# A change to a kernel

A Trainium2 kernel in raw Bass. Each change is traced through the code before it is run; then its result is given, and at the end why.

## The inputs

From the reference program:

~~~python
kernel_name = 'mk_metaformer_d2_conv_nchw128_r2_36a2cf'
~~~

The reference program's inputs, by name, type and shape:

~~~text
x: float32 [4, 64, 128, 128]
L0_conv_s_ll: float32 [64]
L0_conv_s_lh: float32 [64]
L0_conv_s_hl: float32 [64]
L0_conv_s_hh: float32 [64]
L0_conv_w1: float32 [64, 256]
L0_conv_b1: float32 [64]
L0_conv_w2: float32 [256, 64]
L0_conv_b2: float32 [256]
L0_ffn_gate_w: float32 [32, 64]
L0_ffn_gate_b: float32 [32]
L0_ffn_weight1: float32 [32, 65, 256]
L0_ffn_weight2: float32 [32, 257, 64]
L1_conv_w_ud: float32 [64, 64, 9]
L1_conv_w_du: float32 [64, 64, 9]
L1_conv_w_lr: float32 [64, 64, 9]
L1_conv_w_rl: float32 [64, 64, 9]
L1_ffn_router_w: float32 [64, 8]
L1_ffn_router_b: float32 [8]
L1_ffn_expert_w: float32 [8, 64, 64]
L1_ffn_expert_b: float32 [8, 64]
~~~

## The kernel

This version passes the check below. Parts that the changes do not touch are left out, as marked.

~~~python
import numpy as np
import concourse.bass as bass
from concourse import mybir
from contextlib import ExitStack
F32 = mybir.dt.float32
F32R = mybir.dt.float32r
BF16 = mybir.dt.bfloat16
U32 = mybir.dt.uint32
ACT = mybir.ActivationFunctionType
ALU = mybir.AluOpType
AXX = mybir.AxisListType.X
P = 128
B, C, H, W = 4, 64, 128, 128
HP, WP = H // 2, W // 2
JR = 4
N = JR * W
# ... lines 17 to 19 left out
TOK = HP * W
E0, HID, K0 = 32, 256, 8
# ... lines 22 to 24 left out
TAPS = 9
ND = 5
PAD = 8
# ... lines 28 to 33 left out
def wait(engine, sem, count):
    if not isinstance(count, int) or count > 0:
        engine.wait_ge(sem, count)
def settle(engine, sem):
    engine.sem_inc(sem, 1)
def pipelined(engine, step, total, unroll, lag, tail=0, head=1):
# ... lines 40 to 50 left out
class Chain:
    def __init__(self, engine, sem, base=0, count=0):
        self.engine, self.sem, self.base, self.count = engine, sem, base, count
    def __call__(self, instruction):
        self.count += 1
        instruction.then_inc(self.sem, 1)
        self.engine.wait_ge(self.sem, self.base + self.count)
def bcast(ap, axis, count):
    out = ap.unsqueeze(axis)
    shape = list(out.shape)
    shape[axis] = count
    return out.to_broadcast(shape)
class Mem:
# ... lines 64 to 69 left out
    def ps(self, name, shape=(P, 512), dt=F32):
# ... lines 71 to 79 left out
TILES = N // P
TW = P + G2
def load_mixture(sp, g, a):
    def load(dst, src):
        sp.dma_start(dst, src, allow_slow_non_contiguous=True).then_inc(g.mix_loaded, 16)
# ... lines 85 to 90 left out
class Views:
    def __init__(self, tensor, at):
        self.tensor, self.at = tensor, at
    def take(self, *shape, parts=P):
# ... lines 95 to 101 left out
        sizes = {c: s for c, s in zip(names, shape)}
        return v.rearrange(f"p ({' '.join(names)}) -> p {' '.join(names)}", **sizes)
def x_chunk(a, c, t):
    src = a["x"].rearrange("b c (j t) w -> b t c j w", t=2)
    return src[c % B, t][:, c // B * JR:c // B * JR + JR, :]
def setup_block0(nc, g, a):
    with ExitStack() as ctx:
# ... lines 109 to 118 left out
        psT = m.ps("psT")
        psG = m.ps("psG")
        psB = m.ps("psB")
        loaded, ident_ready, const_ready = m.sem("loaded"), m.sem("ident"), m.sem("const")
# ... lines 123 to 129 left out
        with nc.Block() as block:
            @block.sync
            def _(sp):
                def load(dst, src, sem):
                    sp.dma_start(dst, src, allow_slow_non_contiguous=True).then_inc(sem, 16)
# ... lines 135 to 148 left out
            def _(pool):
                pool.memset(g.ident, 0.0).then_inc(ident_ready, 1)
                pool.wait_ge(ident_ready, 1)
                pool.affine_select(out=g.ident, in_=g.ident, compare_op=ALU.not_equal, fill=1.0,
                                   base=0, pattern=[[-1, P]], channel_multiplier=1).then_inc(ident_ready, 1)
            @block.vector
            def _(dve):
# ... lines 156 to 163 left out
                dve.memset(g.E[:, TOK:TOK + PAD], SENTINEL)
                dve.memset(sg[0:C], 1.0)
                dve.memset(sg[C:P], -1.0)
                for q in range(4):
                    part = slice(q * E0, q * E0 + E0)
                    dve.memset(g.hpc[part], float(P * (q % 2)))
                    for p in range(2):
                        dve.memset(g.base[part, p:p + 1], float((2 * p + q // 2) * 2 * TOK + q % 2))
                for i in range(K0):
                    last = dve.memset(g.thr[:, i:i + 1], float(K0 - i))
                link(last)
                dve.wait_ge(ident_ready, 2)
                for q in range(4):
                    dve.tensor_copy(g.swapm[:, q * E0:q * E0 + E0], g.ident[:, (q ^ 1) * E0:(q ^ 1) * E0 + E0])
                for b2 in range(2):
                    dve.tensor_tensor(g.sel64[:, b2 * E0:b2 * E0 + E0],
                                      g.ident[:, 2 * b2 * E0:2 * b2 * E0 + E0],
                                      g.ident[:, (2 * b2 + 1) * E0:(2 * b2 + 2) * E0], ALU.add)
                dve.tensor_copy(g.sele[0:E0], bcast(g.ident[0:E0, 0:E0], 1, 4))
                dve.tensor_tensor(g.Cm[:], g.ident, g.J[:], ALU.subtract).then_inc(const_ready, 1)
                dve.wait_ge(loaded, 16 * NL)
                dve.wait_ge(s_loaded, 16 * NS)
                dve.scalar_tensor_tensor(tmp[:, 0], w2n[:, 1], sg[:], w2n[:, 0], ALU.mult, ALU.add)
                link(dve.scalar_tensor_tensor(tmp[:, 1], w2n[:, 3], sg[:], w2n[:, 2], ALU.mult, ALU.add))
                dve.tensor_tensor(tmp[:, 2], tmp[:, 0], tmp[:, 1], ALU.add)
                link(dve.tensor_tensor(tmp[:, 3], tmp[:, 0], tmp[:, 1], ALU.subtract))
                dve.tensor_scalar(g.b2c[:], tmp[:, 2:4, C], 0.5, None, ALU.mult)
                dve.tensor_scalar(bcomb[:], bcast(tmp[:, 2:4, 0:C], 2, 2), 0.5, None, ALU.mult).then_inc(rec_ready, 1)
# ... lines 192 to 197 left out
                link(dve.tensor_scalar(es[:], es[:], 0.5, None, ALU.mult))
                dve.tensor_tensor(es[:, 1:2], es[:, 1:2], sg[:], ALU.mult)
                link(dve.tensor_tensor(es[:, 3:4], es[:, 3:4], sg[:], ALU.mult))
                T = psT[:, 0:4 * C].rearrange("p (j o) -> p j o", j=4)
                dve.tensor_scalar(tmp[:, 0, 0:C], T[:, 0], es[:, 0:1], None, ALU.mult)
                link(dve.tensor_scalar(tmp[:, 1, 0:C], T[:, 2], es[:, 2:3], None, ALU.mult))
                dve.scalar_tensor_tensor(tmp[:, 2, 0:C], T[:, 1], es[:, 1:2], tmp[:, 0, 0:C], ALU.mult, ALU.add)
                link(dve.scalar_tensor_tensor(tmp[:, 3, 0:C], T[:, 3], es[:, 3:4], tmp[:, 1, 0:C],
                                              ALU.mult, ALU.add))
                dve.tensor_tensor(g.Alow[:, 0], tmp[:, 2, 0:C], tmp[:, 3, 0:C], ALU.add)
                link(dve.tensor_tensor(g.Alow[:, 1], tmp[:, 2, 0:C], tmp[:, 3, 0:C], ALU.subtract))
# ... lines 209 to 213 left out
            def _(act):
# ... lines 215 to 222 left out
                act.activation(es[:], s4[:], ACT.Exp).then_inc(exp_ready, 1)
            @block.tensor
            def _(pe):
                pe.wait_ge(ident_ready, 2)
                pe.wait_ge(loaded, 16 * NL)
                for j in range(4):
                    pe.transpose(psT[:, j * C:j * C + C], w1n[:, j].rearrange("o h c -> o (h c)"), g.ident[0:C, 0:C])
                pe.transpose(psG[:, 0:E0], gwn[:].rearrange("e h c -> e (h c)"), g.ident[0:E0, 0:E0]).then_inc(turned, 1)
                pe.wait_ge(rec_ready, 1)
                for v in range(2):
                    last = pe.transpose(psB[:, v * P:v * P + P], bcomb[:, v].rearrange("p r c -> p (r c)"), g.ident)
# ... lines 234 to 238 left out
def wavelet_mixer(nc, g, a):
    LAG = 5
    PAIRS = CHUNKS // 2
    with ExitStack() as ctx:
        m = Mem(nc, ctx, "wm")
        xc = [m.ps("xc0"), m.ps("xc1")]
        va, rec, tc, tt, lg, tv = (m.ps(n) for n in ("va", "rec", "tc", "tt", "lg", "tv"))
# ... lines 246 to 250 left out
        s.update(zip(("trstd", "glog"), g.scan_sems[1][4:6]))
        exact_ready = m.sem("exact")
        xh, xl = ([m.sb(f"{n}{i}", [P, N], F32R) for i in range(2)] for n in ("xh", "xl"))
        sq_hi, sq_lo, Jr, Cmr = m.sb("sqh", [P, N], F32R), m.sb("sql", [P, N], F32R), g.Jr, m.sb("Cmr", [P, P], F32R)
# ... lines 255 to 261 left out
        with nc.Block() as block:
# ... lines 263 to 302 left out
            def _(pe):
# ... lines 304 to 314 left out
                def low(c):
# ... lines 316 to 319 left out
                    for v in range(2):
                        last = pe.matmul(tv[v * C:v * C + C, 0:N // 2], g.Alow[:, v], nv[:, v], start=True, stop=True)
# ... lines 322 to 339 left out
                def turn(c):
                    wait(pe, s["tcopied"], c)
                    for j in range(JR):
                        last = pe.transpose(tt[:, j * P:j * P + P], buf(c)[:, j * W:j * W + W], g.ident)
                    last.then_inc(s["tturned"], 1)
                def restore(c):
                    wait(pe, s["low_s"], c + 1)
                    wait(pe, s["x1"], c)
                    for v in range(2):
                        last = pe.matmul(rec[:, v * (N // 2):(v + 1) * (N // 2)], g.Brec[:, v], lowS[c % 2],
# ... lines 350 to 367 left out
            def _(act):
# ... lines 369 to 373 left out
                def log_of_variance(c):
                    wait(act, s["var"], c + 1)
                    wait(act, s["normed"], c - 1)
                    act.activation(rr[c % 2], va[:], ACT.Ln, bias=g.eps[:, 0:1]).then_inc(s["lnv"], 1)
                def rstd(c):
                    act.wait_ge(s["lnv"], c + 1)
                    act.activation(rr[c % 2], rr[c % 2], ACT.Exp, scale=-0.5).then_inc(s["rstd"], 1)
                def copy_low(c):
# ... lines 382 to 385 left out
                    act.activation(lowS[c % 2], tv[:, 0:N // 2], ACT.Identity, bias=g.b1[:]).then_inc(s["low_s"], 1)
                def token_rstd(pair):
                    wait(act, s["tvar"], 2 * pair + 2)
                    wait(act, s["glog"], pair)
                    act.activation(trs, tv[:], ACT.Ln, bias=g.eps[:, 1:2]).then_inc(s["tln"], 1)
                    act.wait_ge(s["tln"], pair + 1)
                    act.activation(trs, trs, ACT.Exp, scale=-0.5).then_inc(s["trstd"], 1)
# ... lines 393 to 410 left out
            def _(pool):
                def low_of_square(c):
                    wait(pool, s["high"], c + 1)
                    pool.tensor_tensor(sq_lo[:], sq[c % 2], sq_hi[:].bitcast(F32), ALU.subtract).then_inc(s["parts"], 1)
                def low_of_x(c):
                    wait(pool, s["xhigh"], c + 1)
                    wait(pool, s["centred"], c - 1)
                    pool.tensor_tensor(xl[c % 2][:], buf(c), xh[c % 2][:].bitcast(F32), ALU.subtract
# ... lines 419 to 427 left out
            def _(dve):
# ... lines 429 to 433 left out
                def add_restored(c):
                    wait(dve, s["rec"], c + 1)
                    xv = buf(c).rearrange("p (q v) -> p v q", v=2)
                    for v in range(2):
                        last = dve.scalar_tensor_tensor(xv[:, v], rec[:, v * (N // 2):(v + 1) * (N // 2)],
# ... lines 439 to 444 left out
                def normalise(c):
                    wait(dve, s["rstd"], c + 1)
                    wait(dve, s["low"], c - 1)
                    dve.tensor_tensor(nn[c % 2], xc[c % 2][:], rr[c % 2], ALU.mult).then_inc(s["normed"], 1)
# ... lines 449 to 452 left out
                def scale_logits(pair):
# ... lines 454 to 456 left out
                    at = p * (TOK + PAD) + k * N
                    dve.tensor_tensor(g.E[:, at:at + N], lg[:], trs, ALU.mult).then_inc(s["glog"], 1)
                def block_top(pair):
                    k, p = divmod(pair, B // 2)
                    at = p * (TOK + PAD) + k * N
                    wait(dve, s["glog"], pair + 1)
                    dve.max(out=g.cand[:, p, k * K0:k * K0 + K0], in_=g.E[:, at:at + N])
                for c in range(2):
                    high_of_x(c)
                for c in range(CHUNKS + LAG + 1):
                    if now(c - 3):
                        add_restored(c - 3)
                    if now(c):
                        high_of_square(c)
                    if now(c + 2):
                        high_of_x(c + 2)
                    if now(c - 5) and c % 2 == 0:
                        scale_logits((c - 5) // 2)
                    if c >= 7 and c % 2 == 1:
                        block_top((c - 7) // 2)
                    if now(c - 1):
                        normalise(c - 1)
                    if now(c - 3):
                        copy_tokens(c - 3)
W_NAMES = ("w_ud", "w_du", "w_lr", "w_rl")
def tap_blocks(t, pi):
    Tv = t.rearrange("p (d po c) -> p d po c", d=ND, po=2)
    rows = slice(pi * C, pi * C + C)
    if pi == 0:
        return [(Tv[rows, 0:5, 0, :], 0, 5), (Tv[rows, 1:5, 1, :], 1, 4)]
    return [(Tv[rows, 0:4, 0, :], 1, 4), (Tv[rows, 0:5, 1, :], 0, 5)]
def tap_pieces(t, taps_of):
    for pi in range(2):
        for dst, t0, taps in tap_blocks(t, pi):
            yield dst, taps_of[pi * C:pi * C + C, t0:t0 + 2 * taps - 1:2, :]
def load_taps(sp, g, a, i, wn):
    for h in range(2):
        sp.dma_start(wn[:, h], a[W_NAMES[i]].rearrange("o c t -> o (c t)")).then_inc(g.taps_loaded, 16)
def turn_taps(pe, g, i, wn, unit, out):
    pe.wait_ge(g.taps_loaded, 32 * (i + 1) if i < 2 else 32 * len(W_NAMES))
    wv = wn.rearrange("o h (c t) -> o t (h c)", t=TAPS)
    for t in range(TAPS):
        last = pe.transpose(out[:, t * C:t * C + C], wv[:, t], unit)
    last.then_inc(g.taps_turned, 1)
def copy_taps(dve, g, i, turned, at):
    dst, src = list(tap_pieces(g.T[i][:], turned[:, 0:TAPS * C].rearrange("p (t c) -> p t c", t=TAPS)))[at]
# ... lines 503 to 508 stand in the diff
        v.take(P), v.take(2 * E0), v.take(4, E0), v.take(1), v.take(K0), v.take(2))
    g.small_at = v.at
# ... lines 511 to 517 stand in the diff
        ex = Views(g.X, 0).take(2 * TOK + PAD)
        v = Views(g.X, g.small_at)
        gath, xcg = v.take(2, K0, C), v.take(2, K0, C)
        sqg = gath
        mx, own, oth = v.take(2, 8), v.take(2, 17), v.take(2, 17)
        mg, nb, zt, rz = v.take(2), v.take(2), v.take(2), v.take(2)
        oT = v.take(2, 2, 2, E0)
        v.at -= 4 * K0 * K0
        cmp1, cmp2 = v.take(2, K0, K0), v.take(2, K0, K0)
        cnt, chosen, lst, lst2, wgt = (v.take(2, K0) for _ in range(5))
        jf = v.take(2, K0)
        mean, var, pooled = v.take(2, K0), v.take(2, K0), v.take(2, C)
        rzm = v.take(2, 2)
        hid = g.W1[:, 0:ROUNDS, :]
        hT = g.W1[:, 16:16 + ROUNDS, :].rearrange("p e h -> p (e h)").rearrange(
            "p (t r x) -> p t r x", t=2, r=ROUNDS)
        outS = gath.rearrange("p a k c -> p (a k c)")[:, 0:N]
        idx = m.sb("idx", [P, 2, K0], U32)
        jdx = m.sb("jdx", [P, 2, K0], U32)
        rows = m.sb("rows", [P, 2, K0], U32)
        pT = m.sb("pT", [P, E0, 32])
        warm = m.sb("warm", [P, 1])
        wn, wf = m.sb("wn", [C, 2, C * TAPS]), m.sb("wf", [P, TAPS, C])
        psw, psp, pst, pso = (m.ps(n) for n in ("psw", "psp", "pst", "pso"))
        psh = m.ps("psh", (P, ROUNDS * HID))
        chain, swap_ready, swapped, biased, exped, packed, swapped2, rows_ready, gathered = (
            m.sem(n) for n in ("chain", "swr", "sw", "nb", "exp", "pk", "sw2", "rows", "gath"))
        indexed, vln, vexp, pooled_r, poolT, pT_r, hid_r, hT_r, out_r, oT_r, outT_r, done = (
            m.sem(n) for n in ("mi", "vln", "vexp", "pool", "poolT", "pT", "hid", "hT", "out", "oT", "outT", "dn"))
        hid_s, hid_t, removed, padded_r, shared, mixed, scales_r, out_s = g.setup_sems[2:10]
        taps_copied, taps_lo, cleared = m.sem("tcp"), m.sem("tlo"), m.sem("clr")
        pair_of = [g.E[:, 0:TOK], g.E[:, TOK + PAD:2 * TOK + PAD]]
        rest_of = [g.E[:, 0:TOK + PAD], g.E[:, TOK:2 * TOK + PAD]]
        data_of = [ex[:, 0:TOK], ex[:, TOK + PAD:2 * TOK + PAD]]
        padded = [ex[:, 0:TOK + PAD], ex[:, TOK:2 * TOK + PAD]]
        with nc.Block() as block:
            @block.sync
            def _(sp):
                load_taps(sp, g, a, 0, wn)
                for sem in g.scan_sems[1][4:6] + g.xin[0:B]:
                    sp.sem_clear(sem)
                sp.wait_ge(hid_r, ROUNDS)
                for n in range(2):
                    load_x1(sp, g, n, early_buffer(g, n))
            @block.vector
            def _(dve):
# ... lines 564 to 567 left out
                link(last)
                dve.tensor_copy(mg, mx[:, :, 0]).then_inc(swap_ready, 1)
                dve.wait_ge(swap_ready, 1)
                dve.wait_ge(swapped, 1)
                link(dve.tensor_tensor(mg, psw[:, 0:2], mg, ALU.max))
                link(dve.tensor_scalar(nb, mg, g.gate_b[:], -1.0, ALU.add, ALU.mult))
                dve.tensor_scalar(nb, nb, g.gate_b[:], None, ALU.add).then_inc(biased, 1)
                for p in range(2):
                    dve.max_index(out=idx[:, p], in_max=mx[:, p], in_values=pair_of[p]).then_inc(indexed, 1)
                    dve.wait_ge(indexed, p + 1)
                    dve.tensor_single_scalar(jdx[:, p], idx[:, p], 7, ALU.logical_shift_right)
                    link(dve.tensor_copy(own[:, p, K0:2 * K0], idx[:, p]))
                    dve.tensor_scalar(rows[:, p], own[:, p, K0:2 * K0], 2.0, base[:, p:p + 1],
                                      ALU.mult, ALU.add).then_inc(rows_ready, 1)
                link(dve.tensor_copy(jf, jdx[:]))
                link(dve.scalar_tensor_tensor(jf, jf, float(P), own[:, :, K0:2 * K0], ALU.mult, ALU.add))
                dve.wait_ge(exped, 4)
                dve.tensor_scalar(own[:, :, K0:2 * K0], jf, hpc, None, ALU.add).then_inc(packed, 1)
                dve.wait_ge(packed, 1)
                dve.wait_ge(swapped2, 1)
                link(dve.tensor_copy(oth, psw[:, 64:98].rearrange("p (a b) -> p a b", a=2)))
                shape = [P, 2, K0, K0]
                mine = [own[:, :, i * K0:i * K0 + K0].unsqueeze(3).to_broadcast(shape) for i in range(2)]
                them = [oth[:, :, i * K0:i * K0 + K0].unsqueeze(2).to_broadcast(shape) for i in range(2)]
                dve.tensor_tensor(cmp1, them[0], mine[0], ALU.is_equal)
                link(dve.tensor_tensor(cmp2, them[1], mine[1], ALU.is_lt))
                link(dve.tensor_tensor(cmp1, cmp1, cmp2, ALU.mult))
                link(dve.tensor_tensor(cmp2, them[0], mine[0], ALU.is_gt))
                link(dve.tensor_tensor(cmp1, cmp1, cmp2, ALU.add))
                link(dve.tensor_reduce(cnt, cmp1, AXX, ALU.add))
                dve.tensor_tensor(zt, own[:, :, 16], oth[:, :, 16], ALU.add)
                link(dve.tensor_tensor(chosen, cnt, bcast(thr, 1, 2), ALU.is_lt))
                dve.reciprocal(rz, zt)
                dve.tensor_tensor(lst, chosen, own[:, :, 0:K0], ALU.mult)
                link(dve.tensor_scalar(lst2, chosen, -SENTINEL, SENTINEL, ALU.mult, ALU.add))
                dve.tensor_tensor(wgt, lst, bcast(rz, 2, K0), ALU.mult)
                link(dve.tensor_tensor(lst2, lst2, lst, ALU.add))
                dve.wait_ge(padded_r, 3)
                dve.match_replace(out=rest_of[0], in_to_replace=lst2[:, 0], in_values=padded[0], imm_value=0.0
                                  ).then_inc(removed, 1)
                dve.wait_ge(gathered, 16 * 2 * K0)
                link(dve.tensor_reduce(mean, gath, AXX, ALU.add))
                link(dve.tensor_scalar(mean, mean, 1.0 / C, None, ALU.mult))
                link(dve.tensor_tensor(xcg, gath, bcast(mean, 3, C), ALU.subtract))
# ... lines 612 to 617 stand in the diff
                dve.tensor_reduce(pooled, xcg.rearrange("p a k c -> p a c k"), AXX, ALU.add
                                  ).then_inc(pooled_r, 1)
# ... lines 620 to 641 stand in the diff
                act.wait_ge(cleared, 1)
# ... lines 643 to 648 stand in the diff
                act.activation(var, var, ACT.Exp, scale=-0.5).then_inc(vexp, 1)
                act.activation(warm[:], g.eps[:, 0:1], ACT.Gelu)
                act.wait_ge(padded_r, 3)
                act.wait_ge(poolT, 1)
                act.activation(pT[0:C, :, 0:B], psp[0:C, 0:P].rearrange("p (b e) -> p e b", b=B), ACT.Copy
                               ).then_inc(pT_r, 1)
                for r in range(0, ROUNDS, 2):
                    act.wait_ge(hid_r, r + 2)
                    act.activation(hid[:, r:r + 2], psh[:, r * HID:(r + 2) * HID].rearrange("p (r n) -> p r n", r=2),
                                   ACT.Copy).then_inc(hid_s, 1)
                turned = psh[:].rearrange("p (r t x) -> p t r x", r=ROUNDS, t=2)
                act.wait_ge(hid_t, 1)
                for t in range(2):
                    act.activation(hT[:, t], turned[:, t], ACT.Gelu).then_inc(hT_r, 1)
                act.wait_ge(out_r, 1)
                act.activation(outS, pso[:], ACT.Copy).then_inc(out_s, 1)
                src = psh[0:C, 0:ROUNDS * P].rearrange("c (r j x) -> c r j x", r=ROUNDS, j=GROUPS)[:, :, :, 0:B]
                act.wait_ge(outT_r, 1)
                for h in range(2):
                    last = act.activation(
                        oT[0:C, :, :, h].rearrange("c a b (r j) -> c (a b) r j", r=ROUNDS),
                        src.rearrange("c r j b -> c b r j"), ACT.Copy)
                last.then_inc(oT_r, 1)
                act.wait_ge(scales_r, 1)
                act.wait_ge(outT_r, 2)
                for p in range(2):
                    for h in range(2):
                        last = act.activation(g.D[:, p, h * C:h * C + C], pst[:, p * C:p * C + C], ACT.Copy,
                                              scale=rzm[:, h, p:p + 1])
                last.then_inc(mixed, 1)
                act.wait_ge(mixed, 1)
            @block.gpsimd
            def _(pool):
                pool.memset(ex[:, TOK:TOK + PAD], SENTINEL).then_inc(padded_r, 1)
                pool.memset(pT[0:C], 0.0).then_inc(padded_r, 1)
# ... lines 684 to 689 stand in the diff
                        pool.indirect_dma_start(
                            out=gath[:, p, i, :], out_offset=None,
# ... lines 692 to 707 stand in the diff
                pe.wait_ge(swap_ready, 1)
                pe.matmul(psw[:, 0:2], swapm, mg, start=True, stop=True).then_inc(swapped, 1)
                turn_taps(pe, g, 0, wn[:], g.ident[0:C, 0:C], psh)
# ... lines 711 to 716 stand in the diff
                                     start=True, stop=True)
                last.then_inc(poolT, 1)
                pe.wait_ge(pT_r, 1)
                pe.wait_ge(g.experts_loaded, 16 * 3 * 8)
                for r in range(ROUNDS):
                    for j in range(GROUPS):
                        e = GROUPS * r + j
                        last = pe.matmul(psh[32 * j:32 * j + 32, r * HID:(r + 1) * HID], pT[0:C + 1, e],
                                         g.W1[0:C + 1, e, :], start=True, stop=True)
                    last.then_inc(hid_r, 1)
                for r in range(ROUNDS):
                    pe.wait_ge(hid_s, r // 2 + 1)
                    for t in range(2):
# ... lines 730 to 735 stand in the diff
                        for j in range(GROUPS):
# ... lines 737 to 746 stand in the diff
                              g.ident[0:C, 0:C], start=True, stop=False)
# ... lines 748 to 753 stand in the diff
def load_x1(sp, g, n, buf):
    sp.dma_start(buf, g.x1s[n:n + 1].rearrange("t p n -> p (t n)")).then_inc(g.xin[n % B], 16)
def apply_and_first_scan(nc, g, a):
    BEHIND = 11
# ... lines 758 to 763 stand in the diff
        sq_hi, sq_lo = ([m.sb(f"{n}{i}", [P, N], F32R) for i in range(2)] for n in ("sqh", "sql"))
        Jr = g.Jr
        dl = [m.ps(f"dl{i}") for i in range(2)]
        vv = dl[1]
        banks = [m.ps(f"xc{u}", (P, 2 * N)) for u in range(2)]
        xc = [t[:].rearrange("p (h n) -> p h n", h=2)[:, :, 0:N // 2] for t in banks]
        ps = [m.ps(f"ps{r}") for r in range(2)]
        xin, x2_out = g.xin, m.sems("x2o", B)
        s = {n: m.sem(n) for n in ("delta", "x2", "centred", "squared", "var", "lnv", "rstd", "normed")}
        s.update(zip(("hi", "full", "lo", "conv"), g.scan_sems[0][:4]))
        s.update(zip(("high", "parts"), g.setup_sems[0:2]))
        Xv = g.X[:].rearrange("p (s n) -> p s n", s=2)
        Xl = g.X[:].rearrange("p (s b j w) -> p s b j w", s=2, b=B, j=HP)
        early = [early_buffer(g, b) for b in range(B)]
        late = [g.E[:, b * N:b * N + N] for b in range(B)]
        inner = slice(2, 2 + 64)
        spare = Views(g.E, 6 * N)
        wn, unit = spare.take(2, C * TAPS, parts=C), spare.take(C, parts=C)
        FREE = 4 * PAIRS - BEHIND
        sq_early = [Xv[:, 0, (b + 1) * HP * WP - N:(b + 1) * HP * WP] for b in range(2)]
        sq_late = [g.E[:, (B + b) * N:(B + b) * N + N] for b in range(2)]
        def sq(n):
            return (sq_late if n >= SWITCH else sq_early)[n % 2]
        def buf(n):
            return (late if n >= SWITCH else early)[n % B]
        def halves(t):
            return t.rearrange("p (h n) -> p h n", h=2)
        def line(t, i):
            n = 4 * t - BEHIND + i
            return n if 0 <= n < LINES else None
        with nc.Block() as block:
            @block.sync
            def _(sp):
                def load(n):
                    wait(sp, x2_out[n % B], n // B * 16)
                    wait(sp, s["centred"], n - B + 1)
                    load_x1(sp, g, n, buf(n))
                for n in range(CHUNKS):
                    if n + 2 < CHUNKS:
                        load(n + 2)
                    wait(sp, s["x2"], n + 1)
                    sp.dma_start(g.x2s[n:n + 1].rearrange("t p n -> p (t n)"), buf(n)).then_inc(x2_out[n % B], 16)
                    if n == CHUNKS - B:
                        load_taps(sp, g, a, 1, wn)
                for b in range(B):
                    sp.wait_ge(x2_out[b], 16 * NG)
            @block.tensor
            def _(pe):
                def convolve(n):
                    out = ps[n % 2][:, 0:B * 64].rearrange("p (b w) -> p b w", b=B)
                    pe.wait_ge(s["hi"], n)
                    for t in (g.Tlo, g.Thi):
                        for d in range(ND):
                            pe.matmul(out, t[:, d * P:d * P + P], g.yh[:, :, d:d + 64],
                                      start=(t is g.Tlo and d == 0), stop=False)
                    pe.wait_ge(s["lo"], n)
                    for d in range(ND):
                        last = pe.matmul(out, g.Thi[:, d * P:d * P + P], g.yl[:, :, d:d + 64],
                                         start=False, stop=(d == ND - 1))
                    last.then_inc(s["conv"], 1)
                def delta(n):
                    k, p = divmod(n // 2, 2)
                    at = p * (TOK + PAD) + k * N
                    wait(pe, s["x2"], n)
                    wait(pe, s["lnv"], n - 1)
                    for i in range(2):
                        last = pe.matmul(dl[i][:], g.D[i * C:i * C + C, p], g.E[i * C:i * C + C, at:at + N],
                                         start=True, stop=True)
                    last.then_inc(s["delta"], 2)
                def centre(n):
                    wait(pe, s["x2"], n + 1)
                    wait(pe, s["normed"], n - 1)
                    src = buf(n).rearrange("p (q v) -> p v q", v=2)
                    for h, v in ((0, 0), (1, 1), (0, 1), (1, 0)):
                        rows = slice(h * C, h * C + C)
                        last = pe.matmul(xc[n % 2][v * C:v * C + C, h], g.Cm[rows, rows], src[rows, v],
                                         start=True, stop=True)
                    last.then_inc(s["centred"], 1)
                def variance(n):
                    wait(pe, s["parts"], n + 1)
                    wait(pe, s["high"], n + 1)
                    wait(pe, s["lnv"], n)
                    wait(pe, s["x2"], min(n // 2 * 2 + (4 if n % 2 else 2), CHUNKS))
                    pe.matmul(vv[:], Jr[:], sq_hi[n % 2][:], start=True, stop=False)
                    pe.matmul(vv[:], Jr[:], sq_lo[n % 2][:], start=False, stop=True).then_inc(s["var"], 1)
                for t in range(STEPS):
                    for i in range(4):
                        n = line(t, i)
                        if n is not None and n >= 1:
# ... lines 853 to 860 stand in the diff
                            variance(2 * t)
                            centre(2 * t + 1)
                        if n == FREE:
                            pe.wait_ge(s["normed"], CHUNKS - 1)
                            pe.wait_ge(g.unit_ready, 1)
                            turn_taps(pe, g, 1, wn, unit, banks[0])
            @block.scalar
            def _(act):
                load_ln_exp(nc, act)
                def square(n):
                    wait(act, s["centred"], n + 1)
                    wait(act, s["normed"], n - 1)
                    act.activation(halves(sq(n)), xc[n % 2], ACT.Square).then_inc(s["squared"], 1)
                    wait(act, s["var"], n - 1)
                    act.activation(halves(sq_hi[n % 2][:]), xc[n % 2], ACT.Square).then_inc(s["high"], 1)
                def rstd(n):
                    wait(act, s["var"], n + 1)
                    act.activation(sq(n), vv[:], ACT.Ln, bias=g.eps[:, 0:1]).then_inc(s["lnv"], 1)
                    act.wait_ge(s["lnv"], n + 1)
                    act.activation(sq(n), sq(n), ACT.Exp, scale=-0.5).then_inc(s["rstd"], 1)
                for t in range(PAIRS + 1):
                    if t < PAIRS:
                        square(2 * t)
                    if t >= 1:
                        rstd(2 * t - 1)
                    if t < PAIRS:
                        rstd(2 * t)
                        square(2 * t + 1)
            @block.gpsimd
            def _(pool):
                pool.memset(g.T[1][:], 0.0).then_inc(g.blank[1], 1)
                for n in range(CHUNKS):
                    pool.wait_ge(s["high"], n + 1)
                    pool.wait_ge(s["squared"], n + 1)
                    wait(pool, s["var"], n - 1)
                    pool.tensor_tensor(sq_lo[n % 2][:], sq(n), sq_hi[n % 2][:].bitcast(F32), ALU.subtract
                                       ).then_inc(s["parts"], 1)
            @block.vector
            def _(dve):
                def split(x, n):
                    wait(dve, s["full"], n)
                    dve.wait_ge(s["hi"], n + 1)
                    dve.tensor_tensor(g.yl[:, :, inner], x, g.yh[:, :, inner].bitcast(F32), ALU.subtract
                                      ).then_inc(s["lo"], 1)
                def scan_line(n):
                    x = Xl[:, n % 2, :, n // 2:n // 2 + 1, :].rearrange("p b j w -> p b (j w)")
                    if n == 0:
                        wait(dve, s["normed"], B)
                        dve.tensor_copy(g.yh[:, :, inner], x).then_inc(s["hi"], 1)
                        split(x, 0)
                        return
                    conv = ps[n % 2][:, 0:B * 64].rearrange("p (b w) -> p b w", b=B)
# ... lines 913 to 915 left out
                    dve.scalar_tensor_tensor(g.yh[:, :, inner], conv, 0.0, x, ALU.max, ALU.add
                                             ).then_inc(s["hi"], 1)
# ... lines 918 to 923 left out
                def norm(n):
# ... lines 925 to 927 left out
                    dve.tensor_tensor(Xv[:, :, at:at + JR * WP], xc[n % 2], halves(sq(n)), ALU.mult
# ... lines 929 to 945 left out
def scan_pass(nc, g, a, i):
# ... lines 947 to 949 left out
    with ExitStack() as ctx:
        m = Mem(nc, ctx, f"s{i}")
        ps = [m.ps(f"ps{c}") for c in range(2)]
# ... lines 953 to 959 left out
        taps = {q: m.ps(f"tp{q}", (P, 2 * N)) for q in NEXT}
        unit = m.sb("unit", [C, C])
        folded = m.ps("fold") if i == 3 else None
# ... lines 963 to 971 left out
        with nc.Block() as block:
# ... lines 973 to 987 left out
            def _(pe):
                def convolve(n, u):
                    for c in range(2):
                        out = ps[c][:, 0:2 * 64].rearrange("p (b w) -> p b w", b=2)
# ... lines 992 to 1015 left out
            def _(dve):
                def step(n):
                    j, slot = place(n)
                    x = line(j, slot) if vertical else xs[n % RING][:]
                    for c in range(2):
                        conv = ps[c][:, 0:2 * 64].rearrange("p (b w) -> p b w", b=2)
# ... lines 1022 to 1058 left out
            if turn:
                @block.scalar
                def _(act):
                    def pair_of_rows(k, odd):
                        for c in range(2):
                            act.wait_ge(y_ready[c], 2 * k + 2)
                        for h in range(2):
                            for v in range(2):
                                dst = Xv[h * C:h * C + C, v, :, bass.ds(63 - k, 1), :]
                                src = g.ring[2 * odd + 1 - h][v * C:v * C + C, :, inner]
                                last = act.activation(dst.rearrange("p b j w -> p b (j w)"), src, ACT.Copy)
# ... lines 1070 to 1090 left out
def mixture_constants(m, g):
    g.rx, g.unit, g.rev = m.sb("rx", [P, TW]), m.sb("unit", [P, P]), m.sb("rev", [P, E1])
    g.bb, g.bhi, g.bias = m.sb("bb", [ROWS, 2, C]), m.sb("bhi", [ROWS, 2 * C], F32R), m.sb("bias", [ROWS, 2 * C], F32R)
    g.r16, g.hmask = m.sb("r16", [ROWS, G2]), m.sb("hmask", [ROWS, 2])
    g.sel, g.zero = m.sb("sel", [ROWS, G2, C], F32R), m.sb("zero", [P, 1])
    g.x2 = [[m.sb(f"x2_{u}{i}", [P, N]) for i in range(2)] for u in range(2)]
    g.x2_in = [[m.sem(f"x2i{u}{i}") for i in range(2)] for u in range(2)]
    g.mix_blank, g.mix_folded, g.mix_chain = (m.sem(n) for n in ("mix_blank", "mix_folded", "mix_chain"))
def blank_mixture(pool, g):
# ... lines 1100 to 1103 left out
    pool.memset(g.bias[:].bitcast(F32), 0.0).then_inc(g.mix_blank, 1)
# ... lines 1105 to 1108 left out
def prepare_mixture(dve, g, n, folded):
# ... lines 1110 to 1129 left out
    elif n == BLOCKS + 3:
        dve.wait_ge(g.mix_chain, BLOCKS + 1)
        dve.tensor_tensor(g.bb[:], bcast(g.bn[:], 1, 2), bcast(g.hmask[:], 2, C), ALU.mult).then_inc(g.mix_chain, 1)
# ... lines 1133 to 1135 left out
    elif n == BLOCKS + 5:
        dve.wait_ge(g.mix_chain, BLOCKS + 3)
        dve.tensor_copy(g.bias[2 * G2:4 * G2], g.bhi[2 * G2:4 * G2].bitcast(F32))
    elif n == BLOCKS + 6:
        dve.tensor_tensor(g.bias[4 * G2:ROWS], flat[4 * G2:ROWS], g.bhi[4 * G2:ROWS].bitcast(F32), ALU.subtract)
# ... lines 1141 to 1148 left out
def top2_mixture(nc, g, a, y_out):
# ... lines 1150 to 1156 left out
    with ExitStack() as ctx:
        m = Mem(nc, ctx, "tm")
        rx, unit, rev, zero, sel, bias, wexp, rbias = g.rx, g.unit, g.rev, g.zero, g.sel, g.bias, g.wexp, g.rbias
        x2, x2_in = g.x2, g.x2_in
        yo = [m.sb(f"yo{i}", [P, N]) for i in range(2)]
        nd = [[m.sb(f"nd{u}{i}", [P, 2, N]) for i in range(2)] for u in range(2)]
        Z = [m.sb(f"Z{i}", [P, 2, N]) for i in range(4)]
        V, LV = (m.sb(n, [P, GR]) for n in ("V", "LV"))
        R = [m.sb(f"R{u}", [P, GR]) for u in range(2)]
# ... lines 1166 to 1169 left out
        gT = [m.sb(f"gT{i}", [ROWS, N], F32R) for i in range(2)]
        bankA, bankB = m.ps("bankA"), m.ps("bankB")
        po = [m.ps(f"po{i}") for i in range(2)]
        pg = [m.ps(f"pg{i}", (P, 2 * N)) for i in range(2)]
# ... lines 1174 to 1195 left out
        with nc.Block() as block:
# ... lines 1197 to 1232 left out
            def _(pe):
                def tiles(t, i):
                    n = 2 * t + i
                    wait(pe, s["x3"], n + 1)
                    for bank, t0, done, free in order:
# ... lines 1238 to 1243 left out
                        last.then_inc(s[done], 1)
# ... lines 1245 to 1253 left out
                def broadcast(t, q):
# ... lines 1255 to 1258 left out
                    for h in range(2):
                        at = h * E1 + 2 * ep
                        last = pe.matmul(pg[q % 2][:, h * N:h * N + N], sel[:, at:at + 2].rearrange("p e c -> p (e c)"),
                                         gT[i][:], start=True, stop=True)
                    last.then_inc(s["bcast"], 1)
                def biases(t, i):
                    wait(pe, s["y"], 2 * t + i - 1)
                    pe.matmul(po[i][:], bias[:], gT[i][:], start=True, stop=False, skip_group_check=True)
# ... lines 1267 to 1293 left out
            def _(act):
                load_ln_exp(nc, act)
                def read_tiles(t, i):
# ... lines 1297 to 1300 left out
                    for bank, t0, done, free in order:
                        wait(act, s[done], n + 1)
                        rows = (i * TILES + t0) * 2
                        tv = bank[:, 0:2 * TW].rearrange("p (t x) -> p t x", t=2)
                        for v in range(2):
                            for h in range(2):
                                r = rows + 2 * v + h
                                act.activation(tv[:, v, h * C:h * C + C], tv[:, v, h * C:h * C + C], ACT.Square,
                                               accum_out=V[:, r:r + 1]).then_inc(act_chain, 1)
# ... lines 1310 to 1314 left out
                def rstd(t):
                    act.activation(LV[:], V[:], ACT.Ln, bias=g.eps[:, 1:2], scale=1.0 / C).then_inc(s["lnv"], 1)
                    wait(act, s["gates"], t - 1)
                    act.wait_ge(s["lnv"], t + 1)
                    act.activation(R[t % 2][:], LV[:], ACT.Exp, scale=-0.5).then_inc(s["rstd"], 1)
# ... lines 1320 to 1324 left out
                for t in range(STEPS):
# ... lines 1326 to 1330 left out
                    if now(t - 1):
                        wait(act, s["shifted"], t)
                        act.activation(EX[:], L[:], ACT.Exp).then_inc(s["exp"], 1)
# ... lines 1334 to 1339 left out
            def _(pool):
# ... lines 1341 to 1344 left out
                def scale(t):
                    wait(pool, s["rstd"], t + 1)
                    wait(pool, s["logits"], 4 * t + 4)
                    pool.tensor_tensor(L[:], L0[:], over(R[t % 2][:]), ALU.mult).then_inc(s["logits_used"], 1)
# ... lines 1349 to 1351 left out
                def weigh(t):
# ... lines 1353 to 1356 left out
                    pool.tensor_tensor(F1[:], F1[:], EX[:], ALU.mult).then_inc(s["weighed"], 1)
                def split(t):
                    u = t % 2
                    link = Chain(pool, pool_chain, base=t * POOL_LINKS, count=1)
# ... lines 1361 to 1366 left out
                    link(pool.tensor_tensor(plain, F1[:], over(total[:]), ALU.mult))
                    link(pool.tensor_tensor(scaled, plain, over(R[u][:]), ALU.mult))
                    link(pool.tensor_tensor(gp[u][:, :, 0:2, 0], both, none, ALU.add))
                    link(pool.tensor_tensor(gp[u][:, :, 0:2, 1], both, gp[u][:, :, 0:2, 0].bitcast(F32), ALU.subtract))
# ... lines 1371 to 1384 left out
            def _(dve):
                def z_of(t, q):
# ... lines 1387 to 1391 left out
                    dve.tensor_tensor(Z[q % 4][:], pg[q % 2][:].rearrange("p (h n) -> p h n", h=2), nd[t % 2][i][:],
                                      ALU.mult).then_inc(s["z"], 1)
# ... lines 1394 to 1400 left out
                def choose(t, n):
                    revb = rev[:].unsqueeze(1).to_broadcast(wide)
                    def linked(instruction, count):
                        instruction.then_inc(chain, 1)
                    def before(count):
                        dve.wait_ge(chain, t * LINKS + count)
# ... lines 1407 to 1409 left out
                    elif n == 1:
                        before(1)
                        dve.tensor_tensor(L[:], L[:], over(m1[:]), ALU.subtract).then_inc(s["shifted"], 1)
                    elif n == 2:
                        dve.wait_ge(s["shifted"], t + 1)
                        linked(dve.scalar_tensor_tensor(A_[:], L[:], 0.0, revb, ALU.is_equal, ALU.mult), 2)
# ... lines 1416 to 1422 left out
                    elif n == 5:
                        wait(dve, s["exp"], t + 1)
                        before(4)
                        linked(dve.scalar_tensor_tensor(L[:], F1[:], NEVER, L[:], ALU.mult, ALU.add), 5)
# ... lines 1427 to 1432 left out
                    elif n == 8:
                        before(7)
                        linked(dve.tensor_tensor(A_[:], A_[:], revb, ALU.mult), 8)
# ... lines 1436 to 1465 left out
def metaformer_kernel(nc, a, out):
    g = Shared()
    with ExitStack() as ctx:
        m = Mem(nc, ctx, "g")
        g.x1s = nc.dram_tensor("x1s", [CHUNKS, P, N], F32).ap()
        g.x1tok = nc.dram_tensor("x1tok", [B, HP, W, P], F32).ap()
        g.x2s = nc.dram_tensor("x2s", [CHUNKS, P, N], F32).ap()
# ... lines 1473 to 1479 left out
        g.taps_loaded, g.unit_ready, g.taps_turned, g.taps_hi, g.taps_cleared = (
            m.sem(f"w_{n}") for n in ("ld", "id", "tn", "hi", "clr"))
        g.blank = {1: m.sem("w_b1"), 2: m.sem("w_b2")}
        g.blank[3] = g.blank[2]
        g.scan_sems = [[m.sem(f"{n}{r}") for n in ("hi", "full", "lo", "conv", "turned", "staged")] for r in range(2)]
        g.X = m.sb("X", [P, 2 * SLOT])
        v = Views(g.X, 0)
        g.xr = [v.take(N) for _ in range(XBUFS)]
        g.sq, g.rr, g.nn, g.tsq = ([v.take(N) for _ in range(2)] for _ in range(4))
        g.lowS = [v.take(N // 2) for _ in range(2)]
        g.ts = [v.take(N) for _ in range(4)]
        g.trs = v.take(N)
        v = Views(g.X, 2 * (TOK + PAD))
        g.W1, g.W2 = v.take(E0, HID), v.take(E0, 2, C)
        g.ident, g.Alow, g.Brec, g.Gc = v.take(P), v.take(2, C), v.take(2, P), v.take(2 * E0)
        g.w2bias = v.take(C, parts=E0)
        g.small_at = v.at
        with ExitStack() as early:
            me = Mem(nc, early, "g")
            g.E = me.sb("E", [P, 2 * TOK + PAD])
            g.T = {}
            with ExitStack() as choice:
                mc = Mem(nc, choice, "g")
                g.cand = mc.right("cand", [P, B // 2, NG * K0])
# ... lines 1504 to 1507 left out
                g.Thi, g.Tlo = me.sb("Thi", [P, ND * P], F32R), me.sb("Tlo", [P, ND * P], F32R)
# ... lines 1509 to 1546 left out
~~~

## The check

Each version is built for the chip and then run in the instruction-level simulator with its race detector on. The run must end, and the outputs must be finite and agree with the reference within bounds. A version can fail by a data race, a semaphore race, a deadlock, NaN or inf, wrong values, a read of memory that it has not written, or a refusal by the build. The simulator fills memory that was never written with NaN and refuses most reads of bytes that still belong to an earlier tile. The race detector takes semaphore waits and drains, with what follows from them, as order. Queue order serves between TensorE's matmuls and transposes, except in the row-tile case below; on another engine it does not order a compute instruction's write after an earlier compute instruction's read, whatever the distance. It also counts as data races, when nothing orders them, two engines on one PSUM bank and 32-partition quadrant, reads included; two matmuls from different row tiles of one tiling mode into one bank and quadrant; and two Pool instructions in which different Q7 cores both read or both write the same 16 partitions, the cores being counted from each operand's start partition. A wait on an engine's compute instruction covers its earlier compute instructions. Most reads of SBUF or PSUM bytes last written under another tensor's name are refused, padding included.

## Change 1, to the kernel above

~~~diff
--- before.py
+++ after.py
@@ -503,6 +503,9 @@
     dve.wait_ge(g.blank[i], 1)
     dve.wait_ge(g.taps_turned, i + 1)
     dve.tensor_copy(dst, src)
+def hold_clock(pe, g, out, count):
+    for _ in range(count):
+        pe.matmul(out[:, 0:P], g.ident, g.ident, start=True, stop=True)
 def choice_constants(g):
     v = Views(g.X, g.small_at)
     g.swapm, g.sel64, g.sele, g.hpc, g.thr, g.base = (
@@ -511,7 +514,6 @@
 def expert_choice(nc, g, a):
     GROUPS = 4
     ROUNDS = E0 // GROUPS
-    SHARE = 5 * N
     with ExitStack() as ctx:
         m = Mem(nc, ctx, "ec")
         swapm, sel64, sele, hpc, thr, base = g.swapm, g.sel64, g.sele, g.hpc, g.thr, g.base
@@ -612,6 +614,8 @@
                 link(dve.tensor_tensor(sqg, xcg, xcg, ALU.mult))
                 link(dve.tensor_reduce(var, sqg, AXX, ALU.add))
                 dve.tensor_scalar(var, var, 1.0 / C, None, ALU.mult).then_inc(vln, 1)
+                link(dve.tensor_scalar(rzm[:, 1], rz, hpc, 1.0 / P, ALU.mult, ALU.mult))
+                dve.tensor_tensor(rzm[:, 0], rz, rzm[:, 1], ALU.subtract).then_inc(scales_r, 1)
                 dve.wait_ge(vexp, 2)
                 link(dve.tensor_tensor(wgt, wgt, var, ALU.mult))
                 link(dve.tensor_tensor(xcg, xcg, bcast(wgt, 3, C), ALU.mult))
@@ -620,22 +624,15 @@
                 dve.wait_ge(removed, 1)
                 dve.match_replace(out=rest_of[1], in_to_replace=lst2[:, 1], in_values=padded[1], imm_value=0.0
                                   ).then_inc(removed, 1)
-                link(dve.tensor_scalar(rzm[:, 1], rz, hpc, 1.0 / P, ALU.mult, ALU.mult))
-                dve.tensor_tensor(rzm[:, 0], rz, rzm[:, 1], ALU.subtract).then_inc(scales_r, 1)
                 dve.wait_ge(removed, 2)
-                dve.tensor_tensor(pair_of[0][:, SHARE:TOK], data_of[0][:, SHARE:TOK], pair_of[0][:, SHARE:TOK],
-                                  ALU.subtract).then_inc(done, 1)
                 dve.tensor_tensor(pair_of[1], data_of[1], pair_of[1], ALU.subtract).then_inc(done, 1)
-                dve.wait_ge(done, 2)
+                dve.wait_ge(done, 1)
             @block.scalar
             def _(act):
                 load_ln_exp(nc, act)
                 act.wait_ge(biased, 1)
                 for p in range(2):
                     act.activation(own[:, p, 0:K0], mx[:, p], ACT.Exp, bias=nb[:, p:p + 1]).then_inc(exped, 1)
-                for p in range(2):
-                    act.activation(data_of[p], pair_of[p], ACT.Exp, bias=nb[:, p:p + 1],
-                                   accum_out=own[:, p, 16:17]).then_inc(exped, 1)
                 act.wait_ge(g.taps_turned, 1)
                 act.activation(wf[:], psh[:, 0:TAPS * C].rearrange("p (t c) -> p t c", t=TAPS), ACT.Copy
                                ).then_inc(taps_copied, 1)
@@ -643,6 +640,9 @@
                 act.wait_ge(taps_copied, 1)
                 for hi, src in tap_pieces(g.Thi[:], wf):
                     act.activation(hi, src, ACT.Copy).then_inc(g.taps_hi, 1)
+                for p in range(2):
+                    act.activation(data_of[p], pair_of[p], ACT.Exp, bias=nb[:, p:p + 1],
+                                   accum_out=own[:, p, 16:17]).then_inc(exped, 1)
                 act.wait_ge(vln, 1)
                 act.activation(var, var, ACT.Ln, bias=g.eps[:, 1:2]).then_inc(vexp, 1)
                 act.wait_ge(vexp, 1)
@@ -684,6 +684,10 @@
                 for t in (g.yh, g.yl, g.Thi):
                     pool.memset(t[:].bitcast(F32), 0.0)
                 pool.memset(g.Tlo[:].bitcast(F32), 0.0).then_inc(cleared, 1)
+                pool.wait_ge(cleared, 1)
+                pool.wait_ge(g.taps_hi, 4)
+                for (hi, src), (lo, _) in zip(tap_pieces(g.Thi[:], wf), tap_pieces(g.Tlo[:], wf)):
+                    pool.tensor_tensor(lo, src, hi.bitcast(F32), ALU.subtract).then_inc(taps_lo, 1)
                 for p in range(2):
                     pool.wait_ge(rows_ready, p + 1)
                     for i in range(K0):
@@ -692,16 +696,11 @@
                             in_=g.x1tok.rearrange("b j w (h c) -> (b j w h) c", h=2),
                             in_offset=bass.IndirectOffsetOnAxis(ap=rows[:, p, i:i + 1], axis=0),
                         ).then_inc(gathered, 16)
-                pool.wait_ge(cleared, 1)
+                pool.wait_ge(taps_lo, 4)
                 pool.wait_ge(gathered, 16 * 2 * K0)
                 pool.wait_ge(pooled_r, 1)
-                pool.wait_ge(g.taps_hi, 4)
-                for (hi, src), (lo, _) in zip(tap_pieces(g.Thi[:], wf), tap_pieces(g.Tlo[:], wf)):
-                    pool.tensor_tensor(lo, src, hi.bitcast(F32), ALU.subtract).then_inc(taps_lo, 1)
-                pool.wait_ge(taps_lo, 4)
                 pool.wait_ge(removed, 1)
-                pool.tensor_tensor(pair_of[0][:, 0:SHARE], data_of[0][:, 0:SHARE], pair_of[0][:, 0:SHARE],
-                                   ALU.subtract).then_inc(shared, 1)
+                pool.tensor_tensor(pair_of[0], data_of[0], pair_of[0], ALU.subtract).then_inc(shared, 1)
                 pool.wait_ge(shared, 1)
             @block.tensor
             def _(pe):
@@ -711,6 +710,8 @@
                 pe.wait_ge(packed, 1)
                 pe.matmul(psw[:, 64:98], swapm, own.rearrange("p a b -> p (a b)"), start=True, stop=True
                           ).then_inc(swapped2, 1)
+                pe.wait_ge(gathered, 16 * 2 * K0)
+                hold_clock(pe, g, pso, 20)
                 pe.wait_ge(pooled_r, 1)
                 for p in range(2):
                     last = pe.matmul(psp[0:C, p * 2 * E0:(p + 1) * 2 * E0], pooled[:, p], sel64,
@@ -730,6 +731,7 @@
                         at = r * HID + t * P
                         last = pe.transpose(psh[:, at:at + P], hid[:, r, t * P:t * P + P], g.ident)
                 last.then_inc(hid_t, 1)
+                hold_clock(pe, g, pso, 5)
                 for r in range(ROUNDS):
                     for t in range(2):
                         pe.wait_ge(hT_r, t + 1)
@@ -737,10 +739,12 @@
                             last = pe.matmul(pso[32 * j:32 * j + 32, r * C:r * C + C], hT[:, t, r, 32 * j:32 * j + 32],
                                              g.W2[:, GROUPS * r + j, t, :], start=(t == 0), stop=(t == 1))
                 last.then_inc(out_r, 1)
+                hold_clock(pe, g, pst, 3)
                 pe.wait_ge(out_s, 1)
                 for r in range(ROUNDS):
                     last = pe.transpose(psh[0:C, r * P:r * P + P], outS[:, r * C:r * C + C], g.ident)
                 last.then_inc(outT_r, 1)
+                hold_clock(pe, g, pst, 2)
                 pe.wait_ge(oT_r, 1)
                 for p in range(2):
                     pe.matmul(pst[:, p * C:p * C + C], oT[0:C, p].rearrange("p b h e -> p (b h e)"),
@@ -748,6 +752,7 @@
                     last = pe.matmul(pst[:, p * C:p * C + C], sele[0:E0].rearrange("p q e -> p (q e)"), g.w2bias,
                                      start=False, stop=True)
                 last.then_inc(outT_r, 1)
+                hold_clock(pe, g, pso, 8)
 def early_buffer(g, b):
     at = SLOT + (b + 1) * HP * WP
     return g.X[:, at - N:at]
@@ -758,6 +763,7 @@
     LINES = 128
     PAIRS = CHUNKS // 2
     STEPS = (LINES + BEHIND + 3) // 4
+    FILL = 3
     SWITCH = CHUNKS // 2
     with ExitStack() as ctx:
         m = Mem(nc, ctx, "af")
@@ -853,8 +859,12 @@
                             convolve(n)
                         if i == 0 and t < PAIRS:
                             delta(2 * t)
+                            if t < FILL:
+                                hold_clock(pe, g, ps[0], 3)
                         if i == 1 and t < PAIRS:
                             centre(2 * t)
+                            if t < FILL:
+                                hold_clock(pe, g, ps[0], 6)
                         if i == 2 and 1 <= t <= PAIRS:
                             variance(2 * t - 1)
                         if i == 3 and t < PAIRS:
~~~

### Trace

1. The diff, hunk by hunk.
 - `hold_clock` is new: `count` fp32 matmuls of `g.ident` by `g.ident` into `out[:, 0:P]`, with no semaphore.
 - `SHARE` goes. The `rzm` pair with `scales_r` moves up, after the `vln` producer.
 - DVE: the subtract over `[SHARE:TOK]` goes; the final wait on `done` becomes 1.
 - ACT: the two long Exps (`data_of`, accumulator into `own[:, p, 16:17]`) move after the `Thi` copies.
 - Pool: the `Tlo` subtracts move before the gathers; the final subtract covers all of `pair_of[0]`.
 - PE: `hold_clock` into `pso` (20, 5, 8) and `pst` (3, 2), plus a new wait on `gathered`.
 - `apply_and_first_scan`: `FILL = 3`, with `hold_clock` into `ps[0]` after `delta` and `centre` for t = 0, 1, 2.

2. Operands of `hold_clock`: `g.ident` is `v.take(P)` of `g.X`, above `2 * (TOK + PAD)`, shape [128, 128] fp32. It was built in `setup_block0` and still serves `expert_choice` as a transpose unit. Output is 128 columns, 512 bytes, in one bank. In `apply_and_first_scan`, is `g.ident` still intact? `g.Cm`, `g.D` and others stand elsewhere. X is reused there: `Xv` is `g.X` split in two slots, and `early_buffer(g, b)` is `g.X[:, SLOT + (b+1)*HP*WP - N : SLOT + (b+1)*HP*WP]`. Sizes: TOK = 64*128 = 8192, PAD = 8, so W1 starts at element 16400. E0*HID = 8192, so W2 starts at 24592; W2 is 32*2*64 = 4096, so `ident` starts at 28688 and ends at 28816.

3. Positions of the X writers. The line `Xl = g.X[:].rearrange("p (s b j w) -> p s b j w", s=2, b=B, j=HP)` gives SLOT = B*HP*WP = 4*64*64 = 16384, so X has 32768 elements. With N = 512, early buffers end at 16384 + 4096(b+1): b=0 [19968, 20480), b=1 [24064, 24576), b=2 [28160, 28672), b=3 [32256, 32768). `ident` at [28688, 28816) lies 16 elements past early buffer 2, and is missed by all four. `sq_early` lies in slot 0: [3584, 4096) and [7680, 8192). These too miss it.

4. `norm(n)` writes `Xv[:, :, at:at + JR * WP]`, 256 elements in each slot. Slot 1 position 28688 − 16384 = 12304, so `ident` covers slot offsets 12304 to 12432. Image b=3 begins at 12288, so `norm` of the first chunk of image 3 writes offsets 12288 to 12544 if `at` follows the layout b*4096 + k*256. Chunk order: `xin[n % B]` and `scan_line(0)` waiting on `normed` >= B suggest b = n % 4, so chunk 3 gives `at` = 3*4096 = 12288. The exact `at` lies in lines 925 to 927, left out, but `Xl` reads that layout: at n = 0 `scan_line` takes row 0 of every image after four normed chunks. That fixes chunks 0 to 3 as holding row 0 of the four images, one each, and image 3 is written by one of the first four.

5. The question is therefore whether a PE read of `g.ident` can coincide with the DVE `norm` write. PE runs per step t: i=0 `delta(2t)` then three holds, i=1 `centre(2t)` then six holds, i=2 `variance(2t-1)`, i=3 `variance(2t)`, `centre(2t+1)`. The holds with t = 0, 1, 2 run up to after `centre(4)`. `centre(4)` waits `x2` >= 5 and `normed` >= 3. `delta(4)` waits `x2` >= 4 and `lnv` >= 3. Chunk 3's norm needs `rstd(3)`, hence `var` >= 4, hence `variance(3)` on PE, which by the i=2 line `variance(2 * t - 1)` runs at t = 2, i = 2, after the holds of t = 2 in PE program order. So the norm of chunk 3 follows all 18+9 holds: `matmul` completes in order, and the wait on `var` covers earlier PE instructions. `norm(3)` reads `sq(3)`, made by the Exp after `wait(act, s["var"], n + 1)`. The write is ordered after the reads if image 3 belongs to chunk 3.

6. If another chunk order held, image 3 might be in chunk 2 and the first three holds at t = 2 would race. `x_chunk` states `src[c % B, t]`, with `c // B * JR` as the row group, so image 3 is chunk 3. FILL = 3 sits exactly at this edge: a hold at t = 3 would follow the norm. That closes the data of `ident`. 128 rows by 128 columns also equals rows that no other slot write reaches first: chunks 0 to 2 write 0, 4096, 8192 in each slot.

7. The bank `ps[0]`: `convolve(n)` writes `ps[n % 2]` when `line(t, i)` gives n = 4t − 11 + i >= 1. For t = 0..2 the largest is t=2, i=3: n = 0, and the guard requires n >= 1. So no convolution precedes t = 3, and DVE reads of `ps[0]` start with line 2. The first `convolve` into it has `start` true, and DVE waits on `conv` before it reads. Holds there meet nobody. `dl`, `xc` and `ps` are separate `m.ps` tiles: 2 + 4 + 2 banks, eight.

8. Bank contents in `expert_choice`: `psw`, `psp`, `pst`, `pso` one bank each, `psh` ROUNDS*HID*4 = 8 KiB, four banks; eight total. Hold 20 into `pso` before its first use is read by nobody. Hold 5 into `pso` precedes the W2 matmuls on PE. These go to 32-row output parts at column r*C with `start=(t == 0)`, K = 128. Loop order is r, then t, then j; each (j, r) pair starts its own columns, and its t=1 follows before the next r starts, so quadrant clearing harms nothing.

9. Holds 3 and 2 into `pst` precede its start=True matmuls; nothing printed reads it before `outT_r` >= 2. Hold 8 into `pso` comes last: the ACT read `act.activation(outS, pso[:], ACT.Copy).then_inc(out_s, 1)` is followed by PE's `pe.wait_ge(out_s, 1)`, earlier in PE order. No conflict. `g.ident` in `expert_choice` lies at X [28688, 28816); `ex` covers [0, 16392), and the views from `g.small_at` lie above. It stays untouched.

10. Moved `scales_r`: `rzm[:, 1]` reads `rz` from `dve.reciprocal(rz, zt)`, after which several linked instructions waited, so it has landed; `zt` was linked by the following `chosen`. Its `link` counts on the chain in place. `vln` comes before, so ACT is not held. `rzm[:, 0]` is read by ACT after `scales_r`. `scales_r` counts 1 either way.

11. ACT moved Exps: `own[:, p, 16:17]` and `exped` reach 4 only after `taps_turned` >= 1 and `cleared` >= 1. Is there a cycle? DVE waits `exped` 4 before `packed`. `turn_taps` on PE follows only the swap matmul; line order is swap, `turn_taps`, then `packed`. `cleared` comes from Pool memsets before its gathers. Pool's `Tlo` subtracts wait `taps_hi` 4 from ACT, before the Exps. DVE's `rows_ready` comes before `exped`. ACT needs neither. No cycle.

12. `cleared` still precedes the use of `Thi` and `Tlo`, as does `taps_hi` in Pool's subtracts. `psh` is read by ACT for `wf` under `taps_turned`. Later experts' matmuls overwrite `psh` after `pT_r`, which ACT raises after. Pool reading `wf`: `taps_hi` 4 covers the earlier copy.
 The PE's new wait on `gathered` follows `swapped2`; Pool's gathers depend on `rows_ready` only. No cycle.

13. Pool's full subtract reads `data_of[0]`, written by ACT Exp; it waits `removed` >= 1, which follows DVE's `exped` 4. `match_replace` wrote `rest_of[0]`, which includes `[TOK, TOK+PAD)`; the second, `rest_of[1] = g.E[:, TOK:...]`, starts at TOK and misses `pair_of[0]`. `padded[1]` is only read. The removed DVE half leaves `done` at 1, matching the wait. In place on Pool, same partitions per core.

14. Weighing: the riskiest access is the `g.ident` read at t = 2 against `norm(3)` on the same X bytes. `variance(3)`, issued after those holds, with `wait(act, s["var"], n + 1)`, closes it. `at` itself is unprinted, but `Xl` and chunk order fix it. No certain fault was found; a pass is forecast.

Verdict before the run: it passes the check (chance of passing: 80 in 100).

### Result

The version failed with a data race.

~~~text
RaceCondition: Serialization hazard (Pool instruction with Q7 core 0 reading SBUF partitions 64-79 then Pool instruction with Q7 core 4 reading SBUF partitions 64-79): the earlier instruction is Pool instruction #146 and engine Pool is only synchronized with Pool instructions through #142 when the current instruction issues; two Q7 cores both reading, or both writing, the same 16 SBUF partitions at the same time can corrupt data and hang the Pool engine (seen on trn2 hardware). Make the Pool engine wait for the earlier instruction's completion before it issues the current one.
Earlier instruction:
I-5299 :  PL TensorTensor out=[dt.float32r@g_Tlo_set+41024:[[640, 64], [128, 5], [1, 64]]] in=[dt.float32@ec_wf_set+36864:[[576, 64], [128, 5], [1, 64]], dt.float32@g_Thi_set+41024:[[640, 64], [128, 5], [1, 64]]] op=AluOpType.subtract  update:S[ec_tlo]++1
Current instruction:
I-5303 :  PL DMACopy out=[dt.float32@g_X_set+29659:[[32768, 128], [1, 64]]] in=[dt.float32@x1tok_set:[[64, 65536], [1, 64]], dt.uint32@ec_rows_set:[[16, 128], [1, 1]], R[Pool_last_index_5301]] queue=qPoolDynamic mode=Copy oob_is_err=True cce_op=AluOpType.bypass single_packet=False ant_dge_precooked=False  update:S[ec_gath]+=16
~~~

## Trying a fix

The earlier instruction, Pool #146, is a `Tlo` subtract over 64 partitions. `tap_pieces` yields `pi == 1` last, on rows 64 to 127; cores are counted from the operand's start, so core 0 reads partitions 64-79. The current instruction is a gather whose `rows` operand starts at partition 0 over 128 partitions, so there core 4 reads 64-79. Pool is synchronized only through #142. Change 1 moved the subtracts ahead of the gathers but left `pool.wait_ge(taps_lo, 4)` behind them; `rows_ready` comes from DVE and says nothing of the subtracts. Pool must therefore wait for all four subtracts before the first gather. Moving that wait up keeps the new order and still covers the later subtract. The other printed Pool neighbours have waits: `cleared` before the subtracts, `gathered` before the last one.

~~~diff
--- before.py
+++ after.py
@@ -689,4 +689,5 @@
                 for (hi, src), (lo, _) in zip(tap_pieces(g.Thi[:], wf), tap_pieces(g.Tlo[:], wf)):
                     pool.tensor_tensor(lo, src, hi.bitcast(F32), ALU.subtract).then_inc(taps_lo, 1)
+                pool.wait_ge(taps_lo, 4)
                 for p in range(2):
                     pool.wait_ge(rows_ready, p + 1)
@@ -697,5 +698,4 @@
                             in_offset=bass.IndirectOffsetOnAxis(ap=rows[:, p, i:i + 1], axis=0),
                         ).then_inc(gathered, 16)
-                pool.wait_ge(taps_lo, 4)
                 pool.wait_ge(gathered, 16 * 2 * K0)
                 pool.wait_ge(pooled_r, 1)
~~~

The four subtracts each raise `taps_lo`, so a count of 4 completes them before a gather reads `rows`. No cycle arises: they need `taps_hi` from ACT, which needs `taps_turned` and `cleared`, both reached without a gather. The remaining risk is a second fault hidden by this stop, such as the `g.ident` reads by `hold_clock` in `apply_and_first_scan`; `variance(3)` orders those before `norm(3)` if the left-out `at` follows the layout. A pass is likely. Chance of passing: 88 in 100.

The patched version passed the check.

The run confirms that the moved wait clears the reported race and, as forecast, makes no deadlock; it was not run on a chip. The wait cures the fault and keeps the subtracts ahead of the gathers, as the change set out to do. "The other printed Pool neighbours have waits" is false: nothing stands between the four subtracts themselves, whose same-`pi` pairs keep each core on its own partitions. The two starting at partition 0 needed no wait either.

## Why change 1 failed

The deciding rule is the check's: two Q7 cores may not both read, or both write, the same 16 partitions unordered, the cores being counted from each operand's start. The Trainium skill's GPSIMD reference adds that consecutive Pool instructions are no barrier between cores. Before the change the gathers came first, and `pool.wait_ge(gathered, 16 * 2 * K0)` parted them from the subtracts. A chip is exposed as well: the message names corruption and a hang, as seen on trn2.

The trace in hindsight. Steps 11 to 13 went past the place. Step 12 says of the moved subtracts "`taps_hi` 4 covers the earlier copy", which settles only the ACT-to-Pool data. Its next claim, "Pool's gathers depend on `rows_ready` only", is false after the change: in Pool order the gathers now also stand behind the waits on `cleared` and `taps_hi`. Its "No cycle" still holds. Step 13 tests "same partitions per core" for the final subtract alone. No step put the moved subtracts beside their new Pool neighbour or listed the wait they lost, although step 1 had noted the move. Step 14 then named the `g.ident` read as the riskiest access, while the fault lay in the Pool order.

The printed code was enough: `tap_blocks`, the gather's index over all partitions, the diff's added line `pool.wait_ge(taps_lo, 4)` after the gather loop, and the check's Q7 rule.

The placing of `g.ident` in steps 2 and 3 and the order behind `variance(3)` in step 5 hold, the latter as far as the unprinted `at` allows. The patched version keeps those `hold_clock` lines and passes.

To carry over. When Pool work is moved next to another Pool instruction, an indirect gather included, compare the start partitions of the operands that both sides read, and of those that both sides write.
